# A change to a kernel

A Trainium2 kernel in raw Bass. Each change is traced through the code before it is run; then its result is given, and at the end why.

## The inputs

From the reference program:

~~~python
kernel_name = 'mk_vit_tower_postln_d4_tok_img768_r4_caa705'
~~~

The reference program's inputs, by name, type and shape:

~~~text
x: float32 [32, 3, 112, 112]
L0_tok_conv_w: float32 [192, 3, 16, 16]
L0_tok_conv_b: float32 [192]
L0_tok_pos_table: float32 [1024, 192]
L0_attn_Wq: float32 [192, 192]
L0_attn_Wk: float32 [64, 192]
L0_attn_Wv: float32 [64, 192]
L0_attn_Wo: float32 [192, 64]
L0_ffn_gate_w: float32 [32, 192]
L0_ffn_W1: float32 [32, 192, 512]
L0_ffn_b1: float32 [32, 512]
L0_ffn_W2: float32 [32, 512, 512]
L0_ffn_b2: float32 [32, 512]
L0_ffn_W3: float32 [32, 512, 64]
L0_ffn_b3: float32 [32, 64]
L0_ffn_Wl: float32 [32, 64, 192]
L0_ffn_bl: float32 [32, 192]
L1_attn_W_attn: float32 [192, 576]
L1_attn_b_attn: float32 [576]
L1_attn_W_proj: float32 [192, 192]
L1_attn_b_proj: float32 [192]
L1_ffn_Ws: float32 [192, 9]
L1_ffn_bs: float32 [9]
L1_ffn_W1: float32 [9, 192, 768]
L1_ffn_b1: float32 [9, 768]
L1_ffn_W2: float32 [9, 768, 192]
L1_ffn_b2: float32 [9, 192]
L2_attn_proj_w: float32 [192, 192]
L2_attn_proj_b: float32 [192]
L2_ffn_in_weight: float32 [768, 192]
L2_ffn_in_bias: float32 [768]
L2_ffn_out_weight: float32 [768, 192]
L3_attn_Wq: float32 [192, 768]
L3_attn_Wk: float32 [192, 768]
L3_attn_Wv: float32 [192, 384]
L3_attn_Wg: float32 [192, 384]
L3_attn_Wo: float32 [384, 192]
L3_attn_gn_weight: float32 [384]
L3_attn_gn_bias: float32 [384]
L3_ffn_router_w: float32 [192, 8]
L3_ffn_wi: float32 [8, 192, 768]
L3_ffn_wo: float32 [8, 768, 192]
~~~

## The kernel

This version passes the check below. Parts that the changes do not touch are left out, as marked.

~~~python
from contextlib import ExitStack
import numpy as np
import concourse.bass as bass
from concourse import mybir
F32 = mybir.dt.float32
I32 = mybir.dt.int32
BF16 = mybir.dt.bfloat16
ALU = mybir.AluOpType
ACT = mybir.ActivationFunctionType
AX = mybir.AxisListType.X
ds = bass.ds
B, L = 32, 49
D, DH = 192, 96
TR = 2 * L
NT = B // 2
CT = 2
NCH = NT // CT
CW = CT * TR
CB = CW // L
LANES = range(2)
NSTEP = NCH // 2
NTOK = B * L
PK = 3 * 16 * 16 // 128
SLOT = 128
HEADS, HD = 12, 16
RH, RQK, RV = 6, 128, 64
# ... lines 27 to 38 left out
def constants():
# ... lines 40 to 59 left out
    half = RQK // 2
    p64 = np.arange(L, dtype=np.float64)
    inv = 1.0 / 10000.0 ** (np.arange(half) / half)
    a = p64[:, None] * inv[None]
    zeta = (np.arange(half) + half) / RQK
# ... lines 65 to 79 left out
def hold(eng, sem, value):
    eng.wait_ge(sem, value)
    eng.nop(nofuse=True)
class Chain:
    def __init__(self, eng, sem, per_pass=0):
        self.eng, self.sem, self.n, self.base, self.per_pass = eng, sem, 0, 0, per_pass
    def start(self, i, before=0):
        self.n, self.base = 0, i * self.per_pass + before
    def link(self, ins, alone=False):
        self.n += 1
        ins.then_inc(self.sem, 1)
        if alone:
            hold(self.eng, self.sem, self.base + self.n)
# ... lines 93 to 96 left out
def build(nc, d, out):
    top = ExitStack()
    with top:
# ... lines 100 to 106 left out
        tab = {}
# ... lines 108 to 119 left out
        resident("conv_w", [128, PK, D])
# ... lines 121 to 191 left out
        big = per_lane("big", [128, 6 * CW])
        big2 = per_lane("big2", [128, 3 * CW])
        sc = per_lane("sc", [128, HEADS * TR])
# ... lines 195 to 201 left out
        def half(l, n, rows, cols):
            o = (8 * l + n) * HALF
            return ps_flat[0:rows, o:o + cols]
# ... lines 205 to 207 left out
        class stage:
# ... lines 209 to 211 left out
            def semaphore(self, name):
# ... lines 213 to 221 left out
        def transpose_chunk(pe, src, l, n):
            for k in range(2):
                for j in range(CT):
                    mm = pe.transpose(half(l, n + k, DH, CW)[:, j * TR:(j + 1) * TR], src[:, j, k * DH:(k + 1) * DH],
                                      ident[0:TR, 0:TR])
            return mm
        def project(pe, xT, w, ncols, out_of, kk=2):
            for j in range(CT):
                for k in range(kk):
                    mm = pe.matmul(out_of(j), xT[:, k, j * TR:(j + 1) * TR], w[:, k, 0:ncols],
                                   start=(k == 0), stop=(k == kk - 1))
            return mm
        def project_wide(pe, l, n, rows, w, m, xT=None):
            for k in range(2):
                mm = pe.matmul(half(l, n, rows, CW), w[:, k, m:m + rows], hT[l][:, k, :], start=(k == 0), stop=(k == 1))
            return mm
        def norm_dve(dve, ch, S, l, i, src=None):
# ... lines 239 to 243 left out
            ins.then_inc(S["stats_made"], 1)
        def norm_dve_end(dve, S, l, i, src=None, dst=None):
# ... lines 246 to 250 left out
        def norm_pool(pool, ch, S, l, i):
            hold(pool, S["stats_made"], i + 1)
            ch.link(pool.tensor_scalar(rstd[l][:, :], mv[l][:, :, 1], EPS, None, ALU.add))
            pool.tensor_tensor(rstd[l][:, :], rstd[l][:, :], negh[0:TR, 0:CT], ALU.pow).then_inc(S["rstd_made"], 1)
        def lane_semaphores(ctx, stage_name, names):
            return [{n: ctx.semaphore(f"{stage_name}{l}_{n}") for n in names.split()} for l in LANES]
        def turn_act(act, S, l, n, i):
            act.wait_ge(S["tr_ps"], i + 1)
            act.activation(hT[l][:, :, :], span(l, n, 2, DH, CW), ACT.Copy).then_inc(S["hT_made"], 1)
        def keep(pool, S, l, i, norms):
            hold(pool, S["normed"], norms + 1)
            pool.tensor_copy(H[:, ds((i * 2 + l) * CT, CT), :], A2[l][:, :, :]).then_inc(S["kept"], 1)
        def gather(pool, ch, S, l, chunk, choices):
            ch.link(pool.tensor_copy(find[l][:, :, :], slot_of[:, :, ds(chunk * CT, CT)]), alone=True)
# ... lines 265 to 268 left out
        def end_gathers(pool, S, choices):
            for l in LANES:
                pool.wait_ge(S[l]["gathered"], (NSTEP + 1) * 16 * choices * CT)
        def combine_pool(pool, S, l, i, choices):
            hold(pool, S["gathered"], (i + 1) * (16 * choices * CT))
            pool.tensor_tensor(A0[l][:, :, :], found[l][:, 0, :, :],
                               bc(coef[:, 0, ds((i * 2 + l) * CT, CT)].unsqueeze(2), [TR, CT, D]),
                               ALU.mult).then_inc(S["first_made"], 1)
        def combine_dve(dve, ch, S, l, i, second):
            tiles = ds((i * 2 + l) * CT, CT)
            dve.wait_ge(S["first_made"], i + 1)
            if second is None:
                ch.link(dve.tensor_tensor(A1[l][:, :, :], A0[l][:, :, :], H[:, tiles, :], ALU.add))
                return
            ch.link(dve.tensor_tensor(A1[l][:, :, :], second, bc(coef[:, 1, tiles].unsqueeze(2), [TR, CT, D]), ALU.mult))
            dve.tensor_tensor(A0[l][:, :, :], A0[l][:, :, :], H[:, tiles, :], ALU.add).then_inc(S["found_used"], 1)
            dve.wait_ge(S["found_used"], i + 1)
            ch.link(dve.tensor_tensor(A1[l][:, :, :], A1[l][:, :, :], A0[l][:, :, :], ALU.add))
        def hidden_pe(pe, S, l, w1):
            for m in range(FM):
                mm = project_wide(pe, l, 2 + m, 128, w1, m * 128)
                if m % 2:
                    mm.then_inc(S["hid_ps"], 1)
        def hidden_act(act, S, l, i, bias):
            for m in range(FM):
                act.wait_ge(S["hid_ps"], i * (FM // 2) + m // 2 + 1)
                ins = act.activation(big[l][:, m * CW:(m + 1) * CW], half(l, 2 + m, 128, CW), ACT.Gelu, bias=bias[:, m:m + 1])
            ins.then_inc(S["hid_made"], 1)
        def mlp_out_pe(pe, S, l, i, w2):
            pe.wait_ge(S["hid_made"], i + 1)
            project(pe, big[l][:, :].rearrange("p (k n) -> p k n", k=FM), w2, D, lambda j: half(l, j, TR, D), FM).then_inc(
                S["mlp_ps"], 1)
        def setup():
            with stage() as ctx:
                sem = ctx.semaphore
                loaded, zeros_set = sem("loaded"), sem("zeros_set")
                dve_step = sem("dve_step")
                rope_scores, shifted, exped, rope_probs, turned = (
                    sem("rope_scores"), sem("shifted"), sem("exped"), sem("rope_probs"), sem("turned"))
                zero_proj = sem("zero_proj")
                block = ctx.block()
                zeros = common[:, 0:NT, :].rearrange("p t n -> p (t n)")
                full = 16 * early
                @block.sync
                def _(sp):
                    for dst, src in loads[:early]:
                        sp.dma_start(dst[:], src).then_inc(loaded, 16)
                    sp.wait_ge(loaded, full)
                @block.tensor
                def _(pe):
                    pe.wait_ge(loaded, full)
                    for k in range(2):
                        mm = pe.matmul(ps[0:TR, 0, 0:TR], tab["ropeT"][:, k, :], tab["ropeT"][:, k, :],
                                       start=(k == 0), stop=(k == 1))
                    mm.then_inc(rope_scores, 1)
                    pe.wait_ge(zeros_set, 1)
                    for k in range(2):
                        mm = pe.matmul(ps[0:TR, 1, 0:D], zeros[0:DH, 0:TR], tab["proj_w"][:, k, :],
                                       start=(k == 0), stop=(k == 1))
                    mm.then_inc(zero_proj, 1)
                    pe.wait_ge(rope_probs, 1)
                    pe.transpose(ps[0:TR, 2, 0:TR], sc[0][0:TR, 0:TR], ident[0:TR, 0:TR]).then_inc(turned, 1)
                @block.scalar
                def _(act):
                    act.wait_ge(shifted, 1)
                    act.activation(sc[0][0:TR, 0:TR], sc[0][0:TR, 0:TR], ACT.Exp).then_inc(exped, 1)
                @block.vector
                def _(dve):
                    ch = Chain(dve, dve_step)
                    dve.memset(common[:, :, :], 0.0).then_inc(zeros_set, 1)
                    dve.memset(H[:, NT:NA, :], 0.0)
                    dve.memset(coef[:, :, NT:NA], 0.0)
                    dve.memset(negh[:, :], -0.5)
                    dve.memset(slot_of[:, :, :], 0)
                    for u in range(2):
                        dve.memset(zT[u][64:65, :], 1.0)
                    dve.wait_ge(loaded, full)
                    dve.tensor_copy(before16[:, :], tab["before"][:, :])
                    dve.tensor_copy(ones16[:, :], tab["ones"][0:TR, 0:TR])
                    s = sc[0][0:TR, 0:TR]
                    dve.wait_ge(rope_scores, 1)
                    ch.link(dve.tensor_tensor(s, ps[0:TR, 0, 0:TR], tab["block_neg"][:, :], ALU.add))
                    ch.link(dve.tensor_reduce(small[0][0:TR, 0:1], s, AX, ALU.max))
                    dve.tensor_scalar(s, s, small[0][0:TR, 0:1], None, ALU.subtract).then_inc(shifted, 1)
                    dve.wait_ge(exped, 1)
                    ch.link(dve.tensor_reduce(small[0][0:TR, 1:2], s, AX, ALU.add))
                    ch.link(dve.reciprocal(small[0][0:TR, 2:3], small[0][0:TR, 1:2]))
                    dve.tensor_scalar(s, s, small[0][0:TR, 2:3], None, ALU.mult).then_inc(rope_probs, 1)
                    ch.link(dve.tensor_tensor(tab["pos"][:, :], tab["pos"][:, :], tab["conv_b"][:, :], ALU.add))
                    dve.wait_ge(zero_proj, 1)
                    dve.tensor_tensor(pbias[:, :], ps[0:TR, 1, 0:D], tab["proj_b"][:, :], ALU.add)
                    dve.wait_ge(turned, 1)
                    dve.tensor_copy(ropeP[:, :], ps[0:TR, 2, 0:TR])
        def embed_and_rope_attention():
            with stage() as ctx:
                S = lane_semaphores(ctx, "a", "patches_in emb_ps h0_made tr_ps hT_made v_ps v_made av_ps av_made o_ps "
# ... lines 365 to 392 stand in the diff
                        for l in LANES:
                            pe.wait_ge(S[l]["hT_made"], i * 2 + 1)
                            project(pe, hT[l], tab["wv0"], 64, lambda j: half(l, 4, TR, 128)[:, j * 64:(j + 1) * 64]).then_inc(
                                S[l]["v_ps"], 1)
                        for l in LANES:
                            pe.wait_ge(S[l]["v_made"], i + 1)
                            for j in range(CT):
                                mm = pe.matmul(half(l, 6, 64, CW)[:, j * TR:(j + 1) * TR], v[l][:, j, :], ropeP[:, :],
                                               start=True, stop=True)
                            mm.then_inc(S[l]["av_ps"], 1)
                        for l in LANES:
                            pe.wait_ge(S[l]["av_made"], i + 1)
                            for j in range(CT):
# ... lines 406 to 411 stand in the diff
                        for l in LANES:
# ... lines 413 to 418 stand in the diff
                        for l in LANES:
                            turn_act(act, S[l], l, 2, i * 2)
                        for l in LANES:
                            act.wait_ge(S[l]["v_ps"], i + 1)
                            act.activation(big2[l][0:TR, 0:CT * 64], half(l, 4, TR, CT * 64), ACT.Copy).then_inc(
                                S[l]["v_made"], 1)
                        for l in LANES:
                            act.wait_ge(S[l]["av_ps"], i + 1)
                            act.activation(av[l], half(l, 6, 64, CW), ACT.Copy).then_inc(S[l]["av_made"], 1)
                        for l in LANES:
                            turn_act(act, S[l], l, 2, i * 2 + 1)
                @block.gpsimd
                def _(pool):
                    slots = [buf.rearrange("(t p n) d -> t p (n d)", p=64, n=16) for buf in (slots_in, slots_out)]
                    parts = slots[0].shape[0] // NSTEP
                    assert parts * NSTEP == slots[0].shape[0]
                    ch = Chain(pool, pool_step, 2)
                    for l in LANES:
                        pool.sem_inc(S[l]["kept"], 1)
                    with pool.Fori(0, NSTEP) as i:
                        ch.start(i)
                        for w in slots:
                            for n in range(parts):
                                pool.dma_start(w[ds(i * parts + n, 1)].rearrange("o p n -> (o p) n"),
                                               common[0:64, 0:NT, :].rearrange("p t n -> p (t n)")).then_inc(cleared, 16)
                        for l in LANES:
                            norm_pool(pool, ch, S[l], l, i)
                        for l in LANES:
                            keep(pool, S[l], l, i, i)
                        ch.end()
                    pool.wait_ge(cleared, 2 * NSTEP * parts * 16)
                @block.vector
                def _(dve):
                    ch = Chain(dve, dve_step, 4)
                    with dve.Fori(0, NSTEP) as i:
                        ch.start(i)
                        for l in LANES:
                            dve.wait_ge(S[l]["emb_ps"], i + 1)
                            dve.tensor_tensor(A0[l][:, :, :], span(l, 0, 2, TR, D),
                                              bc(tab["pos"][:, :].unsqueeze(1), [TR, CT, D]), ALU.add).then_inc(
                                S[l]["h0_made"], 1)
                        for l in LANES:
                            dve.wait_ge(S[l]["o_ps"], i + 1)
                            ch.link(dve.tensor_tensor(A1[l][:, :, :], span(l, 0, 2, TR, D), A0[l][:, :, :], ALU.add))
                            norm_dve(dve, ch, S[l], l, i)
                        for l in LANES:
                            dve.wait_ge(S[l]["kept"], i + 1)
                            norm_dve_end(dve, S[l], l, i)
                        for l in LANES:
                            dve.wait_ge(S[l]["logits_ps"], i + 1)
                            dve.tensor_scalar(logits[:, ds((i * 2 + l) * CT, CT), :],
                                              half(l, 4, TR, 64).rearrange("p (t n) -> p t n", t=CT),
                                              1.0, None, ALU.mult)
                        ch.end()
        def route(r):
            E, K = MOE[r]
            with stage() as ctx:
                sem = lambda n: ctx.semaphore(f"r{r}_{n}")
                dve_step, shifted, exped, masked, ranked, tiles_known, starts_ps, slots_known, scattered = map(
                    sem, ("dve_step shifted exped masked ranked tiles_known starts_ps slots_known scattered").split())
                block = ctx.block()
                wide = lambda i: r_wide[i][:, 0:NT * E].rearrange("p (t e) -> p t e", t=NT)
                probs, cand, at_slot = wide(0), wide(1), wide(2)
                hot = [wide(3), wide(4)]
                tiny = lambda i: r_small[0:TR, 512 + i * NT:512 + (i + 1) * NT]
                over_e = lambda x: bc(x.unsqueeze(2), [TR, NT, E])
                order = bc(tab["rank_order"][:, 0:E].unsqueeze(1), [TR, NT, E])
                @block.scalar
                def _(act):
                    act.wait_ge(shifted, 1)
                    act.activation(probs, probs, ACT.Exp).then_inc(exped, 1)
                @block.tensor
                def _(pe):
                    pe.wait_ge(masked, 1)
                    m = lambda j, n=1: mask[:, j * E:(j + n) * E]
                    pe.matmul(ps[0:TR, 0, 0:NT * E], before16[:, :], m(0, NT), start=True, stop=True)
                    for j in range(NT - 1):
                        mm = pe.matmul(ps[0:TR, 0, (j + 1) * E:NT * E].rearrange("p (t e) -> p t e", e=E),
                                       ones16[0:TR, 0:TR], bc(m(j).unsqueeze(1), [TR, NT - 1 - j, E]),
                                       start=False, stop=True, skip_group_check=True)
# ... lines 499 to 578 left out
        def experts(r):
# ... lines 580 to 583 left out
            with stage() as ctx:
                sem = lambda n: ctx.semaphore(f"e{r}_{n}")
# ... lines 586 to 589 left out
                block = ctx.block()
# ... lines 591 to 595 left out
                def _(sp):
                    n = steps(sp)
                    for s in (h1_ps, h1_made, z_ps, y_ps):
                        sp.sem_inc(s, 2)
                    def piece(name, t):
                        e = sp.value_load(exp_of[0:1, ds(t, 1)], min_val=0, max_val=E - 1)
                        return d[name][ds(e, 1)].rearrange("o p n -> (o p) n")
                    def load_x(t, u):
                        sp.dma_start(xin[u][:, :], slots_in[ds(t * SLOT, SLOT), :]).then_inc(x_in[u], 16)
                        sp.dma_start(wA[u][0:DH, 0:2 * HM], piece(f"e{r}_a", t)).then_inc(wa_in[u], 16)
                        if r < 2:
                            hold(sp, h1_made, t + 1)
                            sp.dma_start(b1[u][:, 0:M1], piece(f"e{r}_b1", t)).then_inc(b_in[u], 16)
                    def load_w(t, u):
                        hold(sp, wb_free, t + 1)
                        sp.dma_start(wB[u][:, 0:d[f"e{r}_b"].shape[2]], piece(f"e{r}_b", t)).then_inc(wb_in[u], 16)
                        if r == 0:
                            hold(sp, y_ps, t + 1)
                            sp.dma_start(wC[u][:, :], piece("e0_c", t)).then_inc(wc_in[u], 16)
                        if r == 1:
                            sp.dma_start(wD[u][:, :], piece("e1_d", t)).then_inc(wc_in[u], 16)
                    load_x(0, 0)
                    with sp.Fori(0, n) as i:
                        for u in range(2):
                            t = i * 2 + u
                            hold(sp, h1_ps, t + 2)
                            load_x(t + 1, 1 - u)
                            load_w(t, u)
                    hold(sp, x_in[0], n * 16 + 16)
                    hold(sp, wa_in[0], n * 16 + 16)
                    if r < 2:
                        hold(sp, b_in[0], n * 16 + 16)
                @block.tensor
                def _(pe):
# ... lines 630 to 648 left out
                    with pe.Fori(0, n) as i:
# ... lines 650 to 691 left out
                def _(act):
# ... lines 693 to 714 left out
                    with act.Fori(0, n) as i:
# ... lines 716 to 726 left out
                def _(dve):
                    n = steps(dve)
                    dve.sem_inc(y_made, 2)
                    with dve.Fori(0, n) as i:
# ... lines 731 to 742 left out
                def _(pool):
                    n = steps(pool)
                    pool.sem_inc(y_left, 2)
                    with pool.Fori(0, n) as i:
                        for u in range(2):
                            t = i * 2 + u
                            hold(pool, y_made, t + 3)
                            pool.dma_start(slots_out[ds(t * SLOT, SLOT), :], yo[u][:, :]).then_inc(y_out[u], 16)
                            hold(pool, y_out[u], i * 16 + 16)
                            pool.sem_inc(y_left, 1)
        def causal_attention():
            with stage() as ctx:
                S = lane_semaphores(ctx, "b", "gathered found_used first_made stats_made rstd_made normed kept tr_ps hT_made "
                                    "qk_ps q_made k_made v_ps v_made s_ps s_taken max_made centered exped p_ps pT_made "
                                    "y_ps y_made o_ps logits_ps logits_taken hid_ps hid_made mlp_ps")
                dve_step, pool_step = map(ctx.semaphore, "b_dve_step b_pool_step".split())
                block = ctx.block()
                qk = [x[:, :].rearrange("p (g n) -> p g n", g=6) for x in big]
                v = [x[0:TR, 0:CT * D].rearrange("p (t n) -> p t n", t=CT) for x in big2]
                scores = [x[0:TR, :] for x in sc]
                by_head = lambda x: x.rearrange("p (h n) -> p h n", h=HEADS)
                place = lambda h: (h % 4) * 3 + h // 4
# ... lines 765 to 769 left out
                def _(pe):
# ... lines 771 to 792 left out
                    def values_pe(i, n):
# ... lines 794 to 798 left out
                        for h in range(HEADS):
                            mm = pe.matmul(y_ps[:, h * HD:(h + 1) * HD], pT[l][:, place(h), :],
                                           v[l][:, j, h * HD:(h + 1) * HD], start=True, stop=True)
                        mm.then_inc(S[l]["y_ps"], 1)
                    def v_pe(l):
                        project(pe, hT[l], tab["wv1"], D, lambda j: half(1, 2 * l + j, TR, D)).then_inc(S[l]["v_ps"], 1)
                    with pe.Fori(0, NSTEP) as i:
                        for l in LANES:
                            pe.wait_ge(S[l]["normed"], i * 2 + 1)
                            transpose_chunk(pe, A2[l], l, 2).then_inc(S[l]["tr_ps"], 1)
                        for l in LANES:
                            pe.wait_ge(S[l]["hT_made"], i * 3 + 1)
# ... lines 811 to 818 left out
                        for l in LANES:
                            pe.wait_ge(S[l]["v_made"], i + 1)
# ... lines 821 to 828 left out
                        transpose_chunk(pe, A0[0], 0, 0).then_inc(S[0]["tr_ps"], 1)
                        values_pe(i, 2 * CT - 1)
                        for l in LANES:
                            if l == 1:
                                pe.wait_ge(S[l]["y_made"], i * CT + CT)
                                transpose_chunk(pe, A0[l], l, 0).then_inc(S[l]["tr_ps"], 1)
                            pe.wait_ge(S[l]["hT_made"], i * 3 + 2)
                            project(pe, hT[l], tab["wp1"], D, lambda j: half(l, 2 + j, TR, D)).then_inc(S[l]["o_ps"], 1)
                        for l in LANES:
                            pe.wait_ge(S[l]["normed"], i * 2 + 2)
                            transpose_chunk(pe, A2[l], l, 0).then_inc(S[l]["tr_ps"], 1)
                            pe.wait_ge(S[l]["hT_made"], i * 3 + 3)
                            project(pe, hT[l], tab["gate1"], 9, lambda j: half(l, 0, TR, 18)[:, j * 9:(j + 1) * 9]).then_inc(
# ... lines 842 to 847 left out
                def _(act):
# ... lines 849 to 857 left out
                    with act.Fori(0, NSTEP) as i:
                        for l in LANES:
                            turn_act(act, S[l], l, 2, i * 3)
                        for l in LANES:
                            for g in range(4):
                                act.wait_ge(S[l]["qk_ps"], i * 3 + g // 2 + 1)
                                ins = act.activation(qk[l][:, g, :], half(l, 2 + g, 128, CW), ACT.Identity,
# ... lines 865 to 878 left out
                def _(pool):
# ... lines 880 to 887 left out
                    with pool.Fori(0, NSTEP) as i:
                        ch.start(i, ahead.n)
                        for l in LANES:
                            hold(pool, S[l]["found_used"], i + 1)
                            gather(pool, ch, S[l], l, i * 2 + 2 + l, 2)
                        for l, j in tiles:
                            hold(pool, S[l]["max_made"], i * CT + j + 1)
# ... lines 895 to 906 left out
                def _(dve):
# ... lines 908 to 933 left out
                    def k_dve(i, l):
                        dve.wait_ge(S[l]["qk_ps"], i * 3 + 3)
                        for g in (4, 5):
                            ins = dve.tensor_scalar(qk[l][:, g, :], half(l, 2 + g, 128, CW), tab["bqk1"][:, g:g + 1], None,
                                                    ALU.add)
                        ins.then_inc(S[l]["k_made"], 1)
                    def v_dve(i, l):
                        dve.wait_ge(S[l]["v_ps"], i + 1)
                        dve.tensor_tensor(v[l], span(1, 2 * l, 2, TR, D), bc(tab["bv1"][:, :].unsqueeze(1), [TR, CT, D]),
                                          ALU.add).then_inc(S[l]["v_made"], 1)
# ... lines 944 to 948 left out
                    with dve.Fori(0, NSTEP) as i:
# ... lines 950 to 963 left out
                        for l in LANES:
                            dve.wait_ge(S[l]["o_ps"], i + 1)
# ... lines 966 to 970 left out
                        for l in LANES:
                            dve.wait_ge(S[l]["logits_ps"], i + 1)
                            dve.tensor_tensor(logits[:, ds((i * 2 + l) * CT, CT), 0:9],
                                              half(l, 0, TR, 18).rearrange("p (t n) -> p t n", t=CT),
# ... lines 975 to 980 left out
                        for l in LANES:
                            dve.wait_ge(S[l]["mlp_ps"], i + 1)
                            dve.tensor_tensor(common[:, ds((i * 2 + l) * CT, CT), :], span(l, 0, 2, TR, D),
                                              bc(tab["bcom2"][:, :].unsqueeze(1), [TR, CT, D]), ALU.add)
                        ch.end()
        def ffn_and_retention():
            with stage() as ctx:
                S = lane_semaphores(ctx, "c", "gathered x_used stats_made rstd_made normed kept tr_ps hT_made "
                                    "hid_ps hid_made mlp_ps v_ps v_made g_ps g_made qk_ps qk_taken rotated s_ps p_made "
                                    "pv_ps sums_made mean_ps centered squared sq_made var_ps var_made gstd_made gated o_ps "
                                    "logits_ps logits_taken")
                dve_step, pool_step = map(ctx.semaphore, "c_dve_step c_pool_step".split())
                block = ctx.block()
                v = [x[0:TR, 0:CT * RH * RV].rearrange("p (t n) -> p t n", t=CT) for x in big]
                gate = [x[:, :].rearrange("p (g n) -> p g n", g=3) for x in big2]
                og = [x[:, 0:3 * CW].rearrange("p (g n) -> p g n", g=3) for x in big]
                sq = [x[:, 3 * CW:6 * CW] for x in big]
                rot = lambda l, n: sc[l][:, n * 2 * CW:(n + 1) * 2 * CW].rearrange("p (a n) -> p a n", a=2)
# ... lines 999 to 1005 left out
                o_ps = [span(l, 2, 3, 128, CW).rearrange("p g (b n) -> p g b n", n=L) for l in LANES]
# ... lines 1007 to 1010 left out
                def _(pe):
# ... lines 1012 to 1016 left out
                    with pe.Fori(0, NSTEP) as i:
                        for l in LANES:
                            pe.wait_ge(S[l]["normed"], i * 4 + 2)
                            transpose_chunk(pe, X[l], l, 0).then_inc(S[l]["tr_ps"], 1)
                        for l in LANES:
                            pe.wait_ge(S[l]["hT_made"], i * 3 + 1)
# ... lines 1023 to 1026 left out
                        def turn(l):
                            pe.wait_ge(S[l]["normed"], i * 4 + 3)
                            transpose_chunk(pe, A2[l], l, 0).then_inc(S[l]["tr_ps"], 1)
                        turn(0)
                        for l in LANES:
                            pe.wait_ge(S[l]["hT_made"], i * 3 + 2)
# ... lines 1033 to 1037 left out
                            project(pe, hT[l], tab["wv3"], RH * RV, lambda j: ps[0:TR, 4 * l + 1 + j, 0:RH * RV]).then_inc(
                                S[l]["v_ps"], 1)
# ... lines 1040 to 1044 left out
                        for h in range(RH):
                            for l in LANES:
                                if h == 0:
                                    pe.wait_ge(S[l]["v_made"], i + 1)
                                pe.wait_ge(S[l]["rotated"], i * RH + h + 1)
                                r = rot(l, h % 2)
                                for j in range(CT):
                                    t = slice(j * TR, (j + 1) * TR)
                                    mm = pe.matmul(half(l, 5, TR, CW)[:, t], r[:, 1, t], r[:, 0, t], start=True, stop=True)
# ... lines 1054 to 1065 left out
                        for l in LANES:
                            pe.wait_ge(S[l]["sums_made"], i + 1)
                            pe.matmul(half(l, 0, 128, NG), tab["head_mean"][:, :], gstat(l, 0), start=True, stop=True).then_inc(
                                S[l]["mean_ps"], 1)
                        for l in LANES:
                            pe.wait_ge(S[l]["sq_made"], i + 1)
                            pe.matmul(half(l, 0, 128, NG), tab["head_mean"][:, :], gstat(l, 1), start=True, stop=True).then_inc(
                                S[l]["var_ps"], 1)
                        for l in LANES:
                            pe.wait_ge(S[l]["gated"], i + 1)
                            project(pe, og[l], tab["wo3"], D, lambda j: half(l, 6 + j, TR, D), 3).then_inc(S[l]["o_ps"], 1)
                        for l in LANES:
                            pe.wait_ge(S[l]["normed"], i * 4 + 6)
                            transpose_chunk(pe, A2[l], l, 0).then_inc(S[l]["tr_ps"], 1)
                        for l in LANES:
                            pe.wait_ge(S[l]["hT_made"], i * 3 + 3)
                            project(pe, hT[l], tab["gate3"], 8, lambda j: half(l, 2, TR, 16)[:, j * 8:(j + 1) * 8]).then_inc(
                                S[l]["logits_ps"], 1)
                @block.scalar
                def _(act):
                    with act.Fori(0, NSTEP) as i:
# ... lines 1087 to 1090 left out
                        for l in LANES:
                            turn_act(act, S[l], l, 0, i * 3 + 1)
                            act.wait_ge(S[l]["g_ps"], i + 1)
                            for g in range(3):
                                ins = act.activation(gate[l][:, g, :], half(l, (6, 7, 0)[g], 128, CW), ACT.Silu)
                            ins.then_inc(S[l]["g_made"], 1)
                            act.wait_ge(S[l]["v_ps"], i + 1)
                            act.activation(v[l], ps[0:TR, 4 * l + 1:4 * l + 3, 0:RH * RV], ACT.Copy).then_inc(S[l]["v_made"], 1)
# ... lines 1099 to 1104 left out
                def _(pool):
# ... lines 1106 to 1113 left out
                    with pool.Fori(0, NSTEP) as i:
# ... lines 1115 to 1117 left out
                        for l in LANES:
                            hold(pool, S[l]["x_used"], i + 1)
# ... lines 1120 to 1137 left out
                def _(dve):
# ... lines 1139 to 1148 left out
                    def weigh(i, l, h):
                        dve.wait_ge(S[l]["s_ps"], i * RH + h + 1)
                        dve.tensor_tensor(probs(l, h), half(l, 5, TR, CW).rearrange("p (t n) -> p t n", t=CT),
                                          bc(tab["decayT"][:, h, :].unsqueeze(1), [TR, CT, TR]),
                                          ALU.mult).then_inc(S[l]["p_made"], 1)
                    def first_norm(chain, l, i, n):
                        tiles = ds((i * 2 + l) * CT, CT)
# ... lines 1156 to 1176 left out
                    with dve.Fori(0, NSTEP) as i:
# ... lines 1178 to 1199 left out
                        for l in LANES:
                            dve.wait_ge(S[l]["pv_ps"], i + 1)
                            dve.tensor_reduce(gstat(l, 0), o_ps[l], AX, ALU.add).then_inc(S[l]["sums_made"], 1)
                        for l in LANES:
                            dve.wait_ge(S[l]["mean_ps"], i + 1)
                            ch.link(dve.tensor_copy(gstat(l, 0), half(l, 0, 128, NG)))
                            dve.tensor_tensor(og4[l], o_ps[l], by_image(gstat(l, 0)), ALU.subtract).then_inc(S[l]["centered"], 1)
# ... lines 1207 to 1210 left out
                        for l in LANES:
                            dve.wait_ge(S[l]["var_ps"], i + 1)
                            dve.tensor_scalar(gstat(l, 1), half(l, 0, 128, NG), EPS, None, ALU.add).then_inc(
# ... lines 1214 to 1224 left out
                        for l in LANES:
                            dve.wait_ge(S[l]["o_ps"], i + 1)
# ... lines 1227 to 1229 left out
                        for l in LANES:
                            dve.wait_ge(S[l]["logits_ps"], i + 1)
                            dve.tensor_scalar(logits[:, ds((i * 2 + l) * CT, CT), 0:8],
                                              half(l, 2, TR, 16).rearrange("p (t n) -> p t n", t=CT), 1.0, None,
                                              ALU.mult).then_inc(S[l]["logits_taken"], 1)
                        ch.end()
        def last_norm():
            with stage() as ctx:
                S = lane_semaphores(ctx, "d", "gathered found_used first_made stats_made rstd_made normed stored")
                dve_step, pool_step = map(ctx.semaphore, "d_dve_step d_pool_step".split())
                block = ctx.block()
                rows = out.rearrange("(t p) n -> p t n", p=TR)
                @block.sync
                def _(sp):
                    for l in LANES:
                        sp.sem_inc(S[l]["stored"], 16)
                    with sp.Fori(0, NSTEP) as i:
                        for l in LANES:
                            hold(sp, S[l]["normed"], i + 1)
                            sp.dma_start(rows[:, ds((i * 2 + l) * CT, CT), :], A2[l][:, :, :]).then_inc(S[l]["stored"], 16)
                    for l in LANES:
                        sp.wait_ge(S[l]["stored"], NSTEP * 16 + 16)
                @block.gpsimd
                def _(pool):
# ... lines 1254 to 1256 left out
                    with pool.Fori(0, NSTEP) as i:
# ... lines 1258 to 1260 left out
                        for l in LANES:
                            hold(pool, S[l]["first_made"], i + 1)
# ... lines 1263 to 1268 left out
                def _(dve):
                    ch = Chain(dve, dve_step, 4)
                    with dve.Fori(0, NSTEP) as i:
# ... lines 1272 to 1296 left out
def lay_out(i):
    d = dict(constants())
    rep = lambda v: np.tile(np.asarray(v)[None], (TR, 1))
    x = i["x"].reshape(B, 3, 7, 16, 7, 16).transpose(1, 3, 5, 0, 2, 4).reshape(PK, 128, NCH, CW)
    d["patches"] = x.transpose(2, 1, 0, 3).reshape(NCH, 128, PK * CW)
    d["conv_w"] = rows_k(i["L0_tok_conv_w"].reshape(D, -1).T)
# ... lines 1303 to 1358 left out
~~~

## The check

Each version is built for the chip and then run in the instruction-level simulator with its race detector on. The run must end, and the outputs must be finite and agree with the reference within bounds. A version can fail by a data race, a semaphore race, a deadlock, NaN or inf, wrong values, a read of memory that it has not written, or a refusal by the build. The simulator fills memory that was never written with NaN and refuses most reads of bytes that still belong to an earlier tile.

## Change 1, to the kernel above

~~~diff
--- before.py
+++ after.py
@@ -365,28 +365,31 @@
                                     "stats_made rstd_made normed kept logits_ps logits_taken")
                 dve_step, pool_step, cleared, loaded = map(ctx.semaphore, "a_dve_step a_pool_step a_cleared a_loaded".split())
                 block = ctx.block()
-                patches = [x[:, :].rearrange("p (k n) -> p k n", k=PK) for x in big]
+                place = lambda l, odd: (big, sc)[odd][l][:, :]
+                patches = lambda l, odd: place(l, odd).rearrange("p (k n) -> p k n", k=PK)
                 v = [x[0:TR, 0:CT * 64].rearrange("p (t n) -> p t n", t=CT) for x in big2]
                 av = [x[0:64, 2 * CW:3 * CW] for x in big2]
                 @block.sync
                 def _(sp):
-                    for l in LANES:
-                        sp.dma_start(big[l][:, :], d["patches"][l]).then_inc(S[l]["patches_in"], 16)
-                    with sp.Fori(1, NSTEP) as i:
-                        for l in LANES:
-                            hold(sp, S[l]["emb_ps"], i)
-                            sp.dma_start(big[l][:, :], d["patches"][ds(i * 2 + l, 1)].rearrange("o p n -> (o p) n")
-                                         ).then_inc(S[l]["patches_in"], 16)
+                    for n in range(2 * len(LANES)):
+                        sp.dma_start(place(n % 2, n // 2), d["patches"][n]).then_inc(S[n % 2]["patches_in"], 16)
+                    with sp.Fori(1, NSTEP // 2) as k:
+                        for n in range(2):
+                            for l in LANES:
+                                hold(sp, S[l]["emb_ps"], k * 2 + n - 1)
+                                sp.dma_start(place(l, n), d["patches"][ds(k * 4 + n * 2 + l, 1)].rearrange(
+                                    "o p n -> (o p) n")).then_inc(S[l]["patches_in"], 16)
                     for dst, src in loads[early:]:
                         sp.dma_start(dst[:], src).then_inc(loaded, 16)
                     sp.wait_ge(loaded, 16 * (len(loads) - early))
                 @block.tensor
                 def _(pe):
-                    with pe.Fori(0, NSTEP) as i:
+                    def embed_pe(i, odd):
                         for l in LANES:
                             pe.wait_ge(S[l]["patches_in"], i * 16 + 16)
-                            project(pe, patches[l], tab["conv_w"], D, lambda j: half(l, j, TR, D), PK).then_inc(
+                            project(pe, patches(l, odd), tab["conv_w"], D, lambda j: half(l, j, TR, D), PK).then_inc(
                                 S[l]["emb_ps"], 1)
+                    def step(i, odd, last=False):
                         for l in LANES:
                             pe.wait_ge(S[l]["h0_made"], i + 1)
                             transpose_chunk(pe, A0[l], l, 2).then_inc(S[l]["tr_ps"], 1)
@@ -406,6 +409,10 @@
                                 mm = pe.matmul(half(l, j, TR, D), av[l][:, j * TR:(j + 1) * TR], tab["wo0"][:, :],
                                                start=True, stop=True)
                             mm.then_inc(S[l]["o_ps"], 1)
+                        if not last:
+                            for l in LANES:
+                                pe.wait_ge(S[l]["stats_made"], i + 1)
+                            embed_pe(i + 1, 1 - odd)
                         for l in LANES:
                             pe.wait_ge(S[l]["normed"], i + 1)
                             transpose_chunk(pe, A2[l], l, 2).then_inc(S[l]["tr_ps"], 1)
@@ -413,6 +420,12 @@
                             pe.wait_ge(S[l]["hT_made"], i * 2 + 2)
                             project(pe, hT[l], tab["gate0"], 32, lambda j: half(l, 4, TR, 64)[:, j * 32:(j + 1) * 32]).then_inc(
                                 S[l]["logits_ps"], 1)
+                    embed_pe(0, 0)
+                    with pe.Fori(0, NSTEP // 2 - 1) as k:
+                        step(k * 2, 0)
+                        step(k * 2 + 1, 1)
+                    step(NSTEP - 2, 0)
+                    step(NSTEP - 1, 1, last=True)
                 @block.scalar
                 def _(act):
                     with act.Fori(0, NSTEP) as i:
~~~

### Trace

1. The hunks, in order.
   - Names: the list `patches` over `big` becomes `place(l, odd)`, which picks `big[l]` or `sc[l]`, and a function `patches(l, odd)`.
   - SP: four transfers go out up front (`big[0]`, `big[1]`, `sc[0]`, `sc[1]`). `Fori(1, NSTEP // 2)` then holds on `emb_ps` at `k * 2 + n - 1`. All of them count on `S[l]["patches_in"]`.
   - PE: the embedding moves into `embed_pe(i, odd)`, which writes halves 0 and 1 of each lane. The rest becomes `step(i, odd, last)`.
   - PE: after the `o_ps` matmuls, `step` waits for `stats_made` in both lanes and then embeds step i+1.
   - PE: the loop becomes `embed_pe(0, 0)`, `Fori(0, 1)` with two steps, and two peeled steps.

2. Numbers: TR=98, CW=196, NT=16, NCH=8, NSTEP=4, PK=6. `big` is [128, 6*196] = [128, 1176] and `sc` is [128, 12*98] = [128, 1176]. Both come from `per_lane` with no dtype argument. The DRAM row is PK*CW = 1176 wide, so `sc` fits the transfer and the `(k n)` view with k=6, n=196. No tile is added, so space does not change.

3. Do the chunk indices match? n=0,1 put chunks 0,1 in `big[0]`, `big[1]` (step 0). n=2,3 put chunks 2,3 in `sc[0]`, `sc[1]` (step 1). The SP loop has the one trip k=1: n=0 gives chunks 4,5 into `big`, and n=1 gives chunks 6,7 into `sc`. PE reads step 0 from `big`, 1 from `sc`, 2 from `big`, 3 from `sc`, through `embed_pe(i + 1, 1 - odd)`. Every chunk meets its reader, each lane receives four transfers, and the highest wait is 3*16+16 = 64 = 4*16.

4. Is a buffer overwritten while PE still reads it? Chunk 4 goes to `big[0]` after `emb_ps` >= 1, which the last step-0 embedding matmul raises on completion. Chunk 6 goes to `sc[0]` after `emb_ps` >= 2, raised by the step-1 embedding. `hold` makes SP wait before issuing. The write-after-read side closes for both buffers. `sc[0]` was last used in `setup`, where DVE waits on `turned` after PE's transpose of it. The handover between stages lies in left-out `stage` lines, and nothing printed in the rope stage touches `sc`.

5. Does the early embedding collide in PSUM? It writes `half(l, 0)` and `half(l, 1)` for step i+1. The last DVE read of those is `A1 = span(l, 0, 2) + A0`, a chained instruction ahead of `norm_dve`, which ends by incrementing `stats_made`. PE waits for that count at i+1 for both lanes before either lane's embedding. ScalarE reads halves 2, 3, 4 and 6 here and DVE's logits read uses half 4. If HALF is half a bank, as the eight halves per lane suggest, those sit in other banks than halves 0 and 1. The definition of HALF is left out.

6. Can `half(l, 4)` be rewritten by the next step's `v` projection while DVE still reads logits? DVE runs the logits read of step i before the `h0_made` add of step i+1. PE reaches the projection only after `h0_made` >= i+2, transposes and `hT_made`. This chain does not depend on when the embedding ran. A0 also stays safe: DVE overwrites it after its own A1 add of step i, and PE's transpose of the old A0 preceded `hT_made`, on which `v_ps` and finally `o_ps` depend. Closed.

7. Can the new PE wait deadlock? For i=0, `stats_made` >= 1 needs `o_ps` >= 1, already issued. Embedding 1 needs `patches_in` >= 32, from the upfront transfers. Embedding 2 needs 48, whose transfer needs `emb_ps` >= 1. Embedding 3 needs 64, whose transfer needs `emb_ps` >= 2. Every source lies behind PE's position, so there is no cycle. PE executes steps 0,1 in the loop, then 2, then 3 without a further embedding, making four `emb_ps` increments, as DVE consumes.

8. Does the wait on `patches_in` identify the right transfer? SP now issues, with no wait between, `big[0] <- patches[0]` and `sc[0] <- patches[2]`, both with `.then_inc(S[0]["patches_in"], 16)`. PE's first wait is
   `pe.wait_ge(S[l]["patches_in"], i * 16 + 16)`, i.e. 16 with i=0, followed by reads of `big[0]`. Two increments of 16 are outstanding and either can bring the semaphore to 16. If the `sc[0]` transfer completes first, or its engines' partial increments fill the count, PE reads `big[0]` before chunk 0 has landed.

9. Does the shared SP queue order them? The Trainium skill's DMA page says completion is not FIFO per issuing engine, and warns specifically that two DMAs in flight sharing one semaphore can pass a wait before the earlier one has landed; it asks for one semaphore per in-flight slot. The suspicion therefore does not close on issue order. Lane 1 has the same pair, `big[1]` and `sc[1]`.

10. Did the old code have it? There each lane had one transfer, and the next was issued after `hold(sp, S[l]["emb_ps"], i)`. That required PE to have passed the wait for the preceding transfer, so at most one increment per lane semaphore was outstanding. The upfront second transfer removes that property. The expert stage, with two buffers, uses `x_in[u]` and `wa_in[u]`, one semaphore per slot. `loaded` is shared by many transfers but waited only at the full total.

11. Does it recur later? For k=1, n=0, SP issues chunk 4 into `big[0]` once `emb_ps` >= 1. This does not require chunk 2 in `sc[0]` to have landed. PE's wait for 32 before reading `sc[0]` can be met by chunks 0 and 4. For k=1, n=1, the hold at `emb_ps` >= 2 again leaves chunk 4 possibly outstanding beside chunk 6, so the wait for 48 is ambiguous too. Only the wait for 64 is the full total.

12. Weighing: indices, shapes, buffer reuse, PSUM reuse and progress all close on printed lines, subject to the left-out HALF and stage boundary. The open fault is `patches_in`, met at the very first embedding and independent of the values moved. It is structural on every schedule: two unordered increments can satisfy the wait for 16. A checker of semaphore use would report this ambiguous wait; the unordered `big` read behind it is its consequence. A pass would need the checker to treat the two SP transfers as completing in order. The forecast is a semaphore race on `patches_in`.

Verdict before the run: it fails with a semaphore race (chance of passing: 14 in 100).

### Result

The version failed with a semaphore race.

~~~text
SemaphoreRace: PE (I-201) waits for semaphore $100 a0_patches_in >= 16, which can be met by SP (I-141) (incremented it to 16) and also by SP (I-143) (incremented it to 32): on hardware the wait may pass after either.
~~~

## Trying a fix

Step 8 found it: SP's I-141 and I-143, the `big[0]` and `sc[0]` transfers, can each satisfy PE's I-201 wait for 16 on `a0_patches_in`. Steps 9 and 11 extend it to lane 1 and the wait for 48. Each buffer needs its own semaphore and its own count.

~~~diff
--- before.py
+++ after.py
@@ -363,8 +363,9 @@
             with stage() as ctx:
                 S = lane_semaphores(ctx, "a", "patches_in emb_ps h0_made tr_ps hT_made v_ps v_made av_ps av_made o_ps "
-                                    "stats_made rstd_made normed kept logits_ps logits_taken")
+                                    "stats_made rstd_made normed kept logits_ps logits_taken odd_patches_in")
                 dve_step, pool_step, cleared, loaded = map(ctx.semaphore, "a_dve_step a_pool_step a_cleared a_loaded".split())
                 block = ctx.block()
                 place = lambda l, odd: (big, sc)[odd][l][:, :]
+                arrived = lambda l, odd: S[l][("patches_in", "odd_patches_in")[odd]]
                 patches = lambda l, odd: place(l, odd).rearrange("p (k n) -> p k n", k=PK)
                 v = [x[0:TR, 0:CT * 64].rearrange("p (t n) -> p t n", t=CT) for x in big2]
@@ -373,5 +374,5 @@
                 def _(sp):
                     for n in range(2 * len(LANES)):
-                        sp.dma_start(place(n % 2, n // 2), d["patches"][n]).then_inc(S[n % 2]["patches_in"], 16)
+                        sp.dma_start(place(n % 2, n // 2), d["patches"][n]).then_inc(arrived(n % 2, n // 2), 16)
                     with sp.Fori(1, NSTEP // 2) as k:
                         for n in range(2):
@@ -379,5 +380,5 @@
                                 hold(sp, S[l]["emb_ps"], k * 2 + n - 1)
                                 sp.dma_start(place(l, n), d["patches"][ds(k * 4 + n * 2 + l, 1)].rearrange(
-                                    "o p n -> (o p) n")).then_inc(S[l]["patches_in"], 16)
+                                    "o p n -> (o p) n")).then_inc(arrived(l, n), 16)
                     for dst, src in loads[early:]:
                         sp.dma_start(dst[:], src).then_inc(loaded, 16)
@@ -387,5 +388,5 @@
                     def embed_pe(i, odd):
                         for l in LANES:
-                            pe.wait_ge(S[l]["patches_in"], i * 16 + 16)
+                            pe.wait_ge(arrived(l, odd), i * 8 + 16 - 8 * odd)
                             project(pe, patches(l, odd), tab["conv_w"], D, lambda j: half(l, j, TR, D), PK).then_inc(
                                 S[l]["emb_ps"], 1)
~~~

PE waits for 16 and 32 on each buffer's semaphore, at steps 0 and 2 for `big` and 1 and 3 for `sc`. The second transfer into a buffer follows its earlier embedding through `emb_ps`, so its increment is ordered after the first wait. Two semaphores are added, likely within the limit. The main remaining risk is a fault hidden behind the first one, in the left-out HALF, `link` or stage boundary. Chance of passing: 86 in 100.

The patched version passed the check.

The pass confirms that one semaphore per lane and buffer removes the fault; the waits for 32 and 48 were never reported, and the patched version was not run on a chip. It cures the fault and gives up neither the early embedding nor `sc`, at two more semaphores. The forecast's "left-out HALF, `link`" is partly false: `def link(self, ins, alone=False)` is printed. Its semaphore limit and stage boundary were guesses at left-out lines.

## Why change 1 failed

For a wait for at least a count on a semaphore that transfers in flight raise, a transfer's increment that the wait does not count is safe only when it is ordered after that wait or after the increments that the wait counts. The order of issue on SP gives neither: by the Trainium skill's DMA page, completion is not FIFO per issuing engine. Before the change, `hold(sp, S[l]["emb_ps"], i)` put each later transfer behind PE's wait for the one before it.

On a chip. By that page, increments from the `sc[0]` transfer can fill the count while parts of `big[0]` are unwritten, so a chip would be exposed too. Not run.

The trace in hindsight. Step 8 decided it; step 9 supplied the rule and step 10 what had protected the old loop. The failing run reported only the wait for 16 in lane 0. The ambiguous waits of step 11 follow from the code, and the patched version removes them as well. Step 5 rested on the left-out definition of `HALF`, and step 4 on left-out `stage` lines. The patched version keeps the early embedding and the use of `sc`, so its pass supports both steps in the simulator only.

To carry over. When a load is changed to prefetch into a second buffer, count how many transfers can be outstanding on each semaphore at each wait. If a wait below the total issued can be met by another buffer's transfer, give each buffer its own semaphore, or order that transfer's increment after the wait or after the increments that the wait counts.
